# A change to a kernel

A Trainium2 kernel in raw Bass. Each change is traced through the code before it is run; then its result is given, and at the end why.

## The inputs

The reference program's inputs, by name, type and shape:

~~~text
dense_ctx: float32 [512, 16]
ids: int32 [512, 64]
tbl_0: float32 [1000, 16]
tbl_1: float32 [1250, 16]
tbl_2: float32 [125000, 16]
tbl_3: float32 [1000, 16]
tbl_4: float32 [12500, 16]
tbl_5: float32 [125000, 16]
tbl_6: float32 [1250, 16]
tbl_7: float32 [125000, 16]
tbl_8: float32 [125000, 16]
tbl_9: float32 [125000, 16]
tbl_10: float32 [12500, 16]
tbl_11: float32 [1000, 16]
tbl_12: float32 [125000, 16]
tbl_13: float32 [125000, 16]
tbl_14: float32 [125000, 16]
tbl_15: float32 [1000, 16]
tbl_16: float32 [12500, 16]
tbl_17: float32 [125000, 16]
tbl_18: float32 [1250, 16]
tbl_19: float32 [1250, 16]
tbl_20: float32 [1250, 16]
tbl_21: float32 [125000, 16]
tbl_22: float32 [1000, 16]
tbl_23: float32 [125000, 16]
tbl_24: float32 [125000, 16]
tbl_25: float32 [1250, 16]
tbl_26: float32 [125000, 16]
tbl_27: float32 [1250, 16]
tbl_28: float32 [1250, 16]
tbl_29: float32 [12500, 16]
tbl_30: float32 [12500, 16]
tbl_31: float32 [12500, 16]
tbl_32: float32 [12500, 16]
tbl_33: float32 [125000, 16]
tbl_34: float32 [12500, 16]
tbl_35: float32 [12500, 16]
tbl_36: float32 [1000, 16]
tbl_37: float32 [1250, 16]
tbl_38: float32 [1000, 16]
tbl_39: float32 [12500, 16]
tbl_40: float32 [1000, 16]
tbl_41: float32 [1250, 16]
tbl_42: float32 [1250, 16]
tbl_43: float32 [1000, 16]
tbl_44: float32 [1250, 16]
tbl_45: float32 [1250, 16]
tbl_46: float32 [12500, 16]
tbl_47: float32 [12500, 16]
tbl_48: float32 [1250, 16]
tbl_49: float32 [1000, 16]
tbl_50: float32 [1000, 16]
tbl_51: float32 [12500, 16]
tbl_52: float32 [12500, 16]
tbl_53: float32 [1000, 16]
tbl_54: float32 [1000, 16]
tbl_55: float32 [1000, 16]
tbl_56: float32 [1000, 16]
tbl_57: float32 [1250, 16]
tbl_58: float32 [1000, 16]
tbl_59: float32 [1000, 16]
tbl_60: float32 [1250, 16]
tbl_61: float32 [1250, 16]
tbl_62: float32 [1250, 16]
tbl_63: float32 [1250, 16]
W_top1: float32 [400, 512]
b_top1: float32 [512]
W_top2: float32 [512, 256]
b_top2: float32 [256]
W_top3: float32 [256, 1]
L0_rec_W0: float32 [128, 4096]
L0_rec_b0: float32 [128]
L0_rec_W1: float32 [128, 8192]
L0_rec_b1: float32 [128]
L0_rec_W2: float32 [128, 8192]
L0_rec_b2: float32 [128]
~~~

## The kernel

This version passes the check below. Parts that the changes do not touch are left out, as marked.

~~~python
from contextlib import ExitStack
import numpy as np
import concourse.bass as bass
from concourse import mybir
F32 = mybir.dt.float32
F32R = mybir.dt.float32r
I32 = mybir.dt.int32
ALU = mybir.AluOpType
ACT = mybir.ActivationFunctionType
AX = mybir.AxisListType
P = 128
BATCH, FIELDS, EMBED, HID, DENSE = 512, 64, 16, 128, 16
COLS = 512
CHUNK_B = COLS // EMBED
CHUNKS = BATCH // CHUNK_B
HALF_B = CHUNK_B // 2
SHIFTS = 8
PAIR_SHIFTS = 4
QUAD = 4
# ... lines 20 to 22 left out
TILE_B = HALF_ROWS // EMBED
HALVES, BANK_BLOCKS = 2, BLOCKS // 2
GRAM_BANKS = 2
X0_ROWS = 3 * FIELDS
X1_ROWS = HID + SHIFTS
L2_GROUPS = SHIFTS * SHIFTS // QUAD // QUAD
# ... lines 29 to 38 stand in the diff
COPIES = PAIR_SHIFTS + SHIFTS
LAND_SLOTS = 3
LANDED = 2 * 16
W2_PART = 16
F_BLOCK = 8
HALF_BLOCKS = FIELDS // F_BLOCK
GRAM_BLOCKS = 2 * HALF_BLOCKS
PLAIN_BLOCKS = W2_PART // F_BLOCK
# ... lines 47 to 53 stand in the diff
    return k % HALF_BLOCKS < PLAIN_BLOCKS
def splits_before(k):
    return sum(not is_plain(n) for n in range(k))
class Chunk:
    def __init__(self, n, r):
        self.n, self.r = n, r
        self.par = r % 2
    def plus(self, k):
        return Chunk(self.n, self.r + k)
    def is_(self, number):
        return isinstance(self.n, int) and 2 * self.n + self.r == number
    def count(self, per_chunk, more=0):
        if isinstance(self.n, int):
            return per_chunk * (2 * self.n + self.r) + more
        return self.n * (2 * per_chunk) + (per_chunk * self.r + more)
    def turn(self, per_turn, more=0):
        if isinstance(self.n, int):
            return per_turn * (self.n + self.r // 2) + more
        return self.n * per_turn + (per_turn * (self.r // 2) + more)
class Group:
    def __init__(self, chunk, j, k=None):
        self.chunk, self.j, self.k = chunk, j, k
        self.is_first = chunk.is_(0) and j == -1
        self.has_layer1 = not chunk.is_(CHUNKS - 1)
        self.is_layer1 = self.layer1_at(0)
    def count(self, per_group, more=0):
        return self.chunk.count(GROUPS * per_group, per_group * (1 + self.j) + more)
    def layer1_at(self, back):
        j = self.j - back
        return j in (-1, 0) if self.chunk.is_(0) else self.has_layer1 and j == 2
    def before(self):
        if self.chunk.is_(0):
            return 1 + self.j, min(1 + self.j, 2)
        return 1 + self.j, 1 + (self.has_layer1 and self.j > 2)
# ... lines 88 to 111 stand in the diff
        return self.count(QUAD, at + 1 - QUAD * back)
    def copies(self, more=0):
        return self.chunk.count(COPIES, PAIR_SHIFTS + self.k + more)
    def land_slot(self, n):
        return (PAIR_SHIFTS + self.k + n) % LAND_SLOTS
    def landed(self, n):
        return self.chunk.count(LANDED * COPIES // LAND_SLOTS, LANDED * ((PAIR_SHIFTS + self.k + n) // LAND_SLOTS + 1))
def layer1_group(c):
    if c.is_(0):
        return Group(c, -1, -PAIR_SHIFTS)
    if c.is_(1):
        return Group(c.plus(-1), 0, 0)
    return Group(c.plus(-1), 2, 4)
def layer2_group(c, i):
    if c.is_(0):
        return Group(c, i + 1, PAIR_SHIFTS + 2 * i)
    if i < 2 or c.is_(CHUNKS - 1):
        return Group(c, i, 2 * i)
    return Group(c, i + 1, PAIR_SHIFTS + 2 * i)
def build(nc, ids, field_info, tables, dense, w0a, w0b, w0a_split, w0b_split, w1, w1_split, w2, bias, wt1, wt1d, bt1, wt2, bt2, wt3, ident, mask, out):
    x0_scratch = nc.dram_tensor("x0_scratch", (CHUNKS, X0_ROWS, COLS), F32, kind="Internal").ap()
    x1_scratch = nc.dram_tensor("x1_scratch", (CHUNKS, X1_ROWS, COLS), F32, kind="Internal").ap()
    gram_scratch = nc.dram_tensor("gram_scratch", (HID, HALF_BLOCKS, 2 * CHUNKS, F_BLOCK * HALF_B), F32, kind="Internal").ap()
    with ExitStack() as ctx:
# ... lines 136 to 150 left out
        w0_sb = sb("w0_sb", [P, L1_PLAIN + 1, HID])
# ... lines 152 to 160 left out
        x0_shift = sb("x0_shift", [P, 2, SHIFTS, COLS])
        land = sb("land", [P, LAND_SLOTS, COLS])
        z_float = sb("z_float", [P, FLOAT_SLOTS, QUAD, COLS])
# ... lines 164 to 187 left out
        GRAM_BUFFERS = len(gram_buffers)
# ... lines 189 to 192 left out
        acc1 = ps("acc1", [P, COLS])
# ... lines 194 to 221 left out
        formed = sem("formed")
        halves_formed = sem("halves_formed")
        rounded = sem("rounded")
        halves_rounded = sem("halves_rounded")
        subtracted = sem("subtracted")
        halves_split = sem("halves_split")
        used = sem("used")
        half_used = sem("half_used")
# ... lines 230 to 239 left out
        def _(sp):
            def at(*offsets):
                return [x if isinstance(x, int) else sp.compute_val(x) for x in offsets]
            def wait_all(*waits):
                for s, value in [(s, at(value)[0]) for s, value in waits]:
# ... lines 245 to 248 left out
            sp.dma_start(w_whole[:, 0:L1_SPLIT, :], w0a_split).then_inc(w0_in, 16)
            sp.dma_start(w0b_split_stage, w0b_split).then_inc(w0_in, 16)
            sp.dma_start(w0_sb[:, :, :], w0a).then_inc(w0_in, 16)
            sp.dma_start(w0b_stage, w0b).then_inc(w0_in, 16)
            sp.dma_start(w_whole[:, L1_SPLIT:, :], w1_split).then_inc(w1_split_in, 16)
# ... lines 254 to 256 left out
            def store_x0(c):
                offsets = at(*(c.count(X0_ROWS * COLS, s * (COLS // 2)) for s in range(2)))
                wait_all((gathered[c.par], c.turn(16 * HALF_B, 16 * HALF_B)))
                for s in range(2):
                    src = emb[s * FIELDS:(s + 1) * FIELDS, c.par, :].rearrange("p (r n) -> p r n", r=1)
                    dst = bass.AP(x0_scratch.tensor, offsets[s],
                                  [[COLS, FIELDS], [FIELDS * COLS, 3], [1, COLS // 2]])
                    sp.dma_start(dst, src.to_broadcast([FIELDS, 3, COLS // 2])).then_inc(x0_stored[c.par], 16)
            def load_copies(c, first, end, loaded, *waits):
                offset, = at(c.count(X0_ROWS * COLS, first * SHIFTS * COLS))
                wait_all(*waits)
                sp.dma_start(x0_shift[:, c.par, first:end], bass.AP(
                    x0_scratch.tensor, offset,
                    [[COLS, P], [SHIFTS * COLS, end - first], [1, COLS]])).then_inc(loaded[c.par], 16)
# ... lines 271 to 277 stand in the diff
            def load_x0_base(c):
                if c.is_(0) or c.is_(1):
                    load_copies(c, 0, 1, x0_rest_loaded)
                else:
                    load_copies(c, 0, 1, x0_rest_loaded,
                                (x0_turned, c.count(1, -1)))
            def load_pair(c, m):
                g = layer1_group(c)
                offsets = at(*(c.count(X0_ROWS * COLS, (half * (FIELDS + PAIR_SHIFTS) + m) * COLS) for half in range(2)))
                slot = g.land_slot(m)
                waits = []
                if not (c.is_(0) and m < LAND_SLOTS):
                    waits.append((copied, g.copies(m - LAND_SLOTS + 1)))
                if m == LAND_SLOTS:
                    waits.append((squared, c.count(2, 2)))
                wait_all(*waits)
                for half in range(2):
                    sp.dma_start(land[half * FIELDS:(half + 1) * FIELDS, slot, :], bass.AP(
                        x0_scratch.tensor, offsets[half], [[COLS, FIELDS], [1, COLS]])).then_inc(landed[slot], 16)
            def store_x1(c):
                offsets = at(c.count(X1_ROWS * COLS), c.count(X1_ROWS * COLS, HID * COLS))
                wait_all((x1_ready, c.count(1, 1)))
                for offset, n in zip(offsets, (HID, SHIFTS)):
                    sp.dma_start(bass.AP(x1_scratch.tensor, offset, [[COLS, n], [1, COLS]]),
                                 x1[0:n, :]).then_inc(x1_stored, 16)
            def load_shift(c, i):
                g, n = layer2_group(c, i // 2), i % 2
                offset, = at(c.count(X1_ROWS * COLS, i * COLS))
                waits = [(copied, g.copies(n - LAND_SLOTS + 1))]
                if i == 0:
                    waits.append((x1_stored, c.count(32, 32)))
                wait_all(*waits)
                sp.dma_start(land[:, g.land_slot(n), :], bass.AP(
                    x1_scratch.tensor, offset, [[COLS, P], [1, COLS]])).then_inc(landed[g.land_slot(n)], LANDED)
# ... lines 312 to 318 left out
            def round_(c, near_end=False):
                prev, nxt = c.plus(-1), c.plus(1)
# ... lines 321 to 338 left out
            c0, c1 = Chunk(0, 0), Chunk(0, 1)
# ... lines 340 to 346 left out
            load_x0_base(c0)
            load_pair(c0, 3)
            store_x0(c1)
            load_x0(c1)
            for m in range(PAIR_SHIFTS):
                load_pair(c1, m)
            load_x0_rest(c1)
            store_x1(c0)
            load_x0_base(c1)
            for i in range(5):
                load_shift(c0, i)
            store_x1(c1)
            for t, s in ((bt1_sb[:, :], bt1), (bt2_sb[:, :], bt2), (wt3_sb[:, :], wt3)):
                sp.dma_start(t, s).then_inc(top_in, 16)
            for i in range(5, SHIFTS):
                load_shift(c0, i)
            for i in range(4):
                load_shift(c1, i)
            store_x0(c0.plus(2))
            round_(c1)
            with sp.Fori(0, (CHUNKS - 4) // 2) as n:
                round_(Chunk(n, 2))
                round_(Chunk(n, 3))
            end = Chunk(0, CHUNKS - 1)
            round_(end.plus(-1), near_end=True)
# ... lines 372 to 378 stand in the diff
            sp.dma_start(w2_parts[0], w2[:, 0:W2_PART, :]).then_inc(w2_in[0], 16)
            def load_gram(k):
                half, fb = k // HALF_BLOCKS, k % HALF_BLOCKS
                sp.dma_start(gram_buffers[k % GRAM_BUFFERS].rearrange("p c f b -> p (c f b)"), bass.AP(
                    gram_scratch.tensor, (fb * 2 + half) * CHUNKS * F_BLOCK * HALF_B,
                    [[2 * CHUNKS * FIELDS * HALF_B, HID], [1, CHUNKS * F_BLOCK * HALF_B]],
# ... lines 385 to 392 left out
            def load_w2(part, groups_used, units_used=0):
                sp.wait_ge(used, Group(end, groups_used).count(4, units_used))
# ... lines 395 to 397 left out
            store_gram(end.plus(-2), 1)
# ... lines 399 to 401 left out
            store_gram(end.plus(-1), 0)
            load_w2(3, 3, units_used=2)
            sp.wait_ge(copied, CHUNKS * COPIES)
            sp.dma_start(wt2_sb, wt2).then_inc(wt2_in, 16)
            sp.wait_ge(gram_stored, 2 * 16 * (CHUNKS - 2))
            sp.wait_ge(used, QUAD * ALL_GROUPS)
# ... lines 408 to 412 left out
            sp.wait_ge(x0_turned, CHUNKS)
# ... lines 414 to 419 left out
            sp.wait_ge(gram_stored, 2 * 16 * CHUNKS)
# ... lines 421 to 425 left out
            sp.wait_ge(x1_stored, 32 * CHUNKS)
        @block.gpsimd
        def _(pool):
# ... lines 429 to 431 left out
            def gather(c, js):
                for j in js:
                    pool.indirect_dma_start(
                        out=emb[:, c.par, j * EMBED:(j + 1) * EMBED], out_offset=None, in_=tables,
                        in_offset=bass.IndirectOffsetOnAxis(ap=rows_chunk[:, c.par, j:j + 1], axis=0),
                    ).then_inc(gathered[c.par], 16)
            def low_part(g, pos):
                slot = g.unit_slot(pos)
                pool.wait_ge(rounded, g.units((pos + 1) // 2))
                pool.tensor_tensor(z_lo[:, slot], z[:, slot], z_hi[:, slot].bitcast(F32),
                                   ALU.subtract).then_inc(subtracted, 1)
            def round_(c, look_up=True, groups=GROUPS):
# ... lines 444 to 450 stand in the diff
                        if look_up:
                            upto = -(-HALF_B * (2 * j + pos // 2 + 1) // (2 * groups))
                            gather(c.plus(2), range(done, upto))
                            done = upto
# ... lines 455 to 459 left out
            with pool.Fori(0, (CHUNKS - 4) // 2) as n:
                round_(Chunk(n, 2))
                round_(Chunk(n, 3))
            round_(Chunk(0, CHUNKS - 2), look_up=False)
            round_(Chunk(0, CHUNKS - 1), look_up=False, groups=L2_GROUPS)
        @block.vector
        def _(dve):
            dve.wait_ge(ids_in, 32)
            for part, cols in enumerate((slice(0, 2 * HALF_B), slice(2 * HALF_B, CHUNKS * HALF_B))):
# ... lines 469 to 476 left out
            w0_flat = w0_sb[:, :, :].rearrange("p t o -> p (t o)")
# ... lines 478 to 480 left out
            for k, cols in enumerate(PLAIN_PIECES):
                bank = stage[L1_PIECES + k][:, 0:cols.stop - cols.start]
                dve.wait_ge(w0_staged, L1_PIECES + k + 1)
                dve.tensor_tensor(w0_flat[:, cols], w0_flat[:, cols], bank, ALU.add).then_inc(w0_summed, 1)
            dve.memset(w_sq[FIELDS:P, 1, :].bitcast(F32), 0.0).then_inc(w_sq_split, 1)
            dve.wait_ge(w_sq_rounded, 1)
            dve.tensor_tensor(w_sq[0:FIELDS, 1, :], w0_sb[0:FIELDS, L1_PLAIN, :], w_sq[0:FIELDS, 0, :].bitcast(F32),
# ... lines 488 to 490 left out
                dve.tensor_tensor(piece(w_lo, k), stage_of(k), piece(w_hi, k).bitcast(F32),
                                  ALU.subtract).then_inc(w_split, 1)
            dve.wait_ge(const_in, 48)
            dve.tensor_scalar(bias3_sb[:, :], bias_sb[:, 2:3], float(EMBED), None, ALU.mult).then_inc(bias3_ready, 1)
# ... lines 495 to 512 stand in the diff
            def layer1(c, pos, half=None):
                g, pair = layer1_group(c), L1_PAIR[pos]
                if half != 1:
                    dve.wait_ge(copied, g.copies(pair + 1))
                if pair == 0:
                    dve.wait_ge(x0_loaded[c.par], c.turn(16, 16))
# ... lines 519 to 525 stand in the diff
                    dve.wait_ge(copied, g.copies(pos // 2 + 1))
                if i == 0 and pos == 1:
                    dve.wait_ge(x0_rest_loaded[c.par], c.turn(32, 32))
                tile = QUAD * (pos % 2)
                if half is None:
                    form(g, pos, pos // 2, x0_shift[:, c.par, tile:tile + QUAD])
                else:
                    form_half(g, half, pos // 2, x0_shift[:, c.par, tile + 2 * half:tile + 2 * half + 2])
# ... lines 534 to 543 left out
            def sum1(c):
                dve.wait_ge(x1_ready, c.count(1, 1))
                dve.tensor_reduce(sums[:, 0, bass.ds(c.count(CHUNK_B), CHUNK_B)],
                                  x1[:, :].rearrange("p (b d) -> p b d", d=EMBED), AX.X, ALU.add).then_inc(sum1_ready, 1)
            def sum2(c):
                dve.wait_ge(x2_ready, c.count(1, 1))
                dve.tensor_reduce(sums[:, 1, bass.ds(c.count(CHUNK_B), CHUNK_B)],
                                  x2[:, :].rearrange("p (b d) -> p b d", d=EMBED), AX.X, ALU.add).then_inc(sum2_ready, 1)
            def layer2_middle(c, i):
                layer2(c, i, 2, half=0)
                layer2(c, i, 3)
                split_half(layer2_group(c, i), 0)
                layer2(c, i, 2, half=1)
            def split_square(c):
# ... lines 558 to 568 stand in the diff
                layer2(c, 1, 1)
                split_half(layer2_group(c, 0), 1)
                sum1(c)
                layer2(c, 1, 0)
                form_blocks(prev)
# ... lines 574 to 586 stand in the diff
                layer2(c, 3, 0)
                layer2_middle(c, 3)
                layer2(nxt, 0, 1)
                split_half(layer2_group(c, 3), 1)
                layer2(nxt, 0, 0)
            c0, c1 = Chunk(0, 0), Chunk(0, 1)
# ... lines 593 to 610 stand in the diff
                layer2_middle(c0, i)
                after = (c0, i + 1) if i < L2_GROUPS - 1 else (c1, 0)
                layer2(*after, 1)
                split_half(layer2_group(c0, i), 1)
                layer2(*after, 0)
            round_(c1)
            with dve.Fori(0, (CHUNKS - 4) // 2) as n:
                round_(Chunk(n, 2))
                round_(Chunk(n, 3))
            end = Chunk(0, CHUNKS - 1)
            round_(end.plus(-1))
            prev = end.plus(-1)
            layer2_middle(end, 0)
            layer2(end, 1, 1)
            split_half(layer2_group(end, 0), 1)
            sum1(end)
            layer2(end, 1, 0)
            form_blocks(prev)
            layer2_middle(end, 1)
            layer2(end, 2, 1)
            split_half(layer2_group(end, 1), 1)
            sum2(prev)
            layer2(end, 2, 0)
            layer2_middle(end, 2)
            layer2(end, 3, 1)
            split_half(layer2_group(end, 2), 1)
            layer2(end, 3, 0)
            layer2_middle(end, 3)
            split_half(layer2_group(end, 3), 1)
            form_blocks(end)
            sum2(end)
            def split_w2(part):
                tiles = slice((part - 1) * W2_PART, part * W2_PART)
# ... lines 644 to 656 left out
        def _(act):
            def to_bank(g, n, bank, released=None):
                slot = g.land_slot(n)
                act.wait_ge(landed[slot], g.landed(n))
                if released is not None:
# ... lines 662 to 670 stand in the diff
                if not (c.is_(0) or c.is_(1)):
                    act.wait_ge(x0_stored[c.par], c.turn(32))
# ... lines 673 to 687 stand in the diff
                    act.wait_ge(used, layer1_group(c.plus(-1)).count(4, 3))
                    act.wait_ge(square_split, c.count(1))
                if not (c.is_(0) or c.is_(1)):
                    act.wait_ge(sum1_ready, c.count(1))
                    act.wait_ge(x1_stored, c.count(32))
                src = land[0:FIELDS, layer1_group(c).land_slot(0), :]
                act.activation(z_sq[0:FIELDS, :], src, ACT.Square).then_inc(squared, 1)
                act.activation(x1[0:FIELDS, :], src, ACT.Square).then_inc(squared, 1)
            def take_x1(c):
                act.wait_ge(used, layer1_group(c).count(4, 4))
# ... lines 698 to 702 left out
                act.activation(x1[:, :], acc1[:, :], ACT.Identity, bias=bias_sb[:, 0:1]).then_inc(x1_ready, 1)
            def take_x2(c):
                act.wait_ge(used, layer2_group(c, 3).count(4, 4))
# ... lines 706 to 714 left out
            def take_gram(c, half, bank):
                act.wait_ge(gram_done, c.count(HALVES, half + 1))
                if bank == 0 and not (c.is_(0) and half == 0):
                    act.wait_ge(gram_stored, c.count(32, 16 * half))
                act.activation(gram[:, :, :].rearrange("p f (k r b) -> p r k b f", k=BANK_BLOCKS, r=GRAM_BANKS)[:, bank],
                               gram_banks[bank].rearrange("p (k b f) -> p k b f", k=BANK_BLOCKS, f=FIELDS),
                               ACT.Copy).then_inc(gram_staged, 1)
            def round_(c, look_up=True):
                prev, nxt = c.plus(-1), c.plus(1)
                a, b, m, d, e, f = (layer2_group(c, 0), layer2_group(c, 1), layer1_group(nxt),
                                    layer2_group(c, 2), layer2_group(c, 3), layer2_group(nxt, 0))
                to_bank(b, 0, 0, released_by_layer2(a, 0))
                if look_up:
                    take_rows(c.plus(2))
                round_half(a, 0)
                take_x2(prev)
                round_unit(a, 3)
                round_half(a, 1)
                to_bank(b, 1, 1, released_by_layer2(a, 1))
                round_unit(b, 1)
                to_bank(m, 0, 0, released_by_layer2(b, 0))
                round_half(b, 0)
                take_x2t(prev)
                round_unit(b, 3)
# ... lines 739 to 751 stand in the diff
                round_half(d, 0)
                round_unit(d, 3)
                take_x1(nxt)
                take_gram(prev, 0, 1)
                round_half(d, 1)
                to_bank(e, 1, 1, released_by_layer2(d, 1))
                round_unit(e, 1)
                round_half(e, 0)
                to_bank(f, 0, 0, released_by_layer2(e, 0))
                round_unit(e, 3)
                take_gram(prev, 1, 0)
                round_half(e, 1)
                to_bank(f, 1, 1, released_by_layer2(e, 1))
                round_unit(f, 1)
                take_gram(prev, 1, 1)
            c0, c1 = Chunk(0, 0), Chunk(0, 1)
            g0, g1 = layer1_group(c0), layer1_group(c1)
            take_rows(c0)
            take_rows(c1)
            act.wait_ge(w0_in, 64)
            for k in range(L1_PIECES):
                act.activation(stage[k], w0b_split_flat[:, k * COLS:(k + 1) * COLS], ACT.Copy).then_inc(w0_staged, 1)
            for k, cols in enumerate(PLAIN_PIECES):
# ... lines 775 to 778 left out
            act.wait_ge(w0_summed, L1_PIECES + len(PLAIN_PIECES))
            act.activation(w_sq[:, 0, :], w0_sb[:, L1_PLAIN, :], ACT.Copy).then_inc(w_sq_rounded, 1)
            act.wait_ge(w1_split_in, 16)
            for k in range(L1_PIECES, SPLIT_PIECES):
                before = k - L1_PIECES
                if L1_PIECES <= before < len(stage):
                    act.wait_ge(w0_summed, before + 1)
                else:
                    act.wait_ge(w_split, before + 1 if before < L1_PIECES else k - len(stage) + 1)
                act.activation(stage_of(k), piece(w_whole, k), ACT.Copy)
                act.activation(piece(w_hi, k), piece(w_whole, k), ACT.Copy).then_inc(w_rounded, 1)
            to_bank(g0, 0, 0)
            to_bank(g0, 1, 1)
            square(c0)
            to_bank(g0, 2, 0, (formed, 1))
            round_unit(g0, 1)
# ... lines 795 to 811 stand in the diff
            round_unit(first, 1)
            for i in range(L2_GROUPS):
                g = layer2_group(c0, i)
                after = layer2_group(c0, i + 1) if i < L2_GROUPS - 1 else layer2_group(c1, 0)
                to_bank(after, 0, 0, released_by_layer2(g, 0))
                round_half(g, 0)
                round_unit(g, 3)
                if i == 0:
                    take_x1(c1)
                round_half(g, 1)
                to_bank(after, 1, 1, released_by_layer2(g, 1))
                round_unit(after, 1)
            round_(c1)
            with act.Fori(0, (CHUNKS - 4) // 2) as n:
                round_(Chunk(n, 2))
                round_(Chunk(n, 3))
            end = Chunk(0, CHUNKS - 1)
            prev = end.plus(-1)
            round_(prev, look_up=False)
            for i in range(L2_GROUPS):
                g = layer2_group(end, i)
                after = layer2_group(end, i + 1) if i < L2_GROUPS - 1 else None
                if after:
                    to_bank(after, 0, 0, released_by_layer2(g, 0))
                round_half(g, 0)
# ... lines 837 to 881 left out
            for m, bank in enumerate((acc1[:, :], operand[0][:, :], operand[1][:, :], z_ps[:, 0, :])):
                act.wait_ge(top1_done, m + 1)
                act.activation(h1[:, m, :], bank, ACT.Relu, bias=bt1_sb[:, m:m + 1]).then_inc(h1_ready, 1)
            for m, bank in enumerate((turn_gram_ps[:, :], x0t_ps[:, :, :].rearrange("p b f -> p (b f)"))):
                act.wait_ge(top2_done, m + 1)
                act.activation(h2[:, m, :], bank, ACT.Relu, bias=bt2_sb[:, m:m + 1]).then_inc(h2_ready, 1)
            act.wait_ge(top3_done, 1)
# ... lines 889 to 899 stand in the diff
                    mm = pe.matmul(acc[:, :], w[:, tile, :], zz[:, slot, q, :], start=False, stop=stop and n == 2)
                return mm
            def split_unit(g, pos, acc, tile0, stop=False):
                pe.wait_ge(subtracted, g.units((pos + 1) // 2))
# ... lines 904 to 914 stand in the diff
                if not c.is_(0):
                    pe.wait_ge(x1_ready, c.count(1))
                float_unit(g, acc1, w0_sb, 0, start=True)
                split_unit(g, 1, acc1, 0)
                pe.wait_ge(square_split, c.count(1, 1))
# ... lines 920 to 926 stand in the diff
                    tile0 = L1_SPLIT + (SPLIT_UNITS * i + pos - 1) * QUAD
                    if pos == 0:
                        if i == 0 and not c.is_(0):
                            pe.wait_ge(x2_ready, c.count(1))
                        float_unit(g, acc2, w1_sb, QUAD * i, start=i == 0)
                    elif pos == 2:
                        halves_unit(g, acc2, tile0)
                    else:
                        if i == L2_GROUPS - 1 and pos == 3 and not c.is_(0):
                            pe.wait_ge(gram_staged, c.count(BLOCKS))
                        split_unit(g, pos, acc2, tile0, stop=i == L2_GROUPS - 1 and pos == 3)
            def turn_x0(c):
                for b in range(BLOCKS):
                    t = pe.transpose(x0t_ps[:, b, :], x0_shift[:, c.par, 0, b * P:(b + 1) * P], ident_sb[:, :])
# ... lines 941 to 948 left out
            def gram_of(c, half):
# ... lines 950 to 954 left out
                for k in range(BANK_BLOCKS):
                    b = half * BANK_BLOCKS + k
                    for r in range(GRAM_BANKS):
                        rows = slice(r * HALF_ROWS, (r + 1) * HALF_ROWS)
                        mm = pe.matmul(gram_banks[r][:, k * TILE_B * FIELDS:(k + 1) * TILE_B * FIELDS],
                                       x2t[rows, b * P:(b + 1) * P],
                                       blocks[rows, b].rearrange("p b f -> p (b f)"), start=True, stop=True)
                mm.then_inc(gram_done, 1)
            def round_(c, last=False):
                prev = c.plus(-1)
# ... lines 965 to 975 left out
                layer2(c, 3, range(QUAD))
                turn_x0(c)
            c0 = Chunk(0, 0)
            pe.wait_ge(w0_summed, L1_PIECES + len(PLAIN_PIECES))
            pe.wait_ge(w_sq_split, 2)
            pe.wait_ge(w_split, L1_PIECES)
            layer1(c0)
            layer1(c0.plus(1))
# ... lines 984 to 986 left out
            for i in range(L2_GROUPS):
                layer2(c0, i, range(QUAD))
            turn_x0(c0)
            round_(c0.plus(1))
            with pe.Fori(0, (CHUNKS - 4) // 2) as n:
                round_(Chunk(n, 2))
                round_(Chunk(n, 3))
            end = Chunk(0, CHUNKS - 1)
            round_(end.plus(-1))
            round_(end, last=True)
            top_banks = (acc1[:, :], operand[0][:, :], operand[1][:, :], z_ps[:, 0, :])
            def top1_begin(m):
                pe.matmul(top_banks[m], wt1d_sb[:, m * P:(m + 1) * P], dense_sb, start=True, stop=False)
# ... lines 1000 to 1006 stand in the diff
                acc = z_ps[:, 1, half * half_b:(half + 1) * half_b]
                first, last = fb == 0, fb == HALF_BLOCKS - 1
                if is_plain(k):
                    pe.wait_ge(gram_loaded[k % GRAM_BUFFERS], 16 * (k // GRAM_BUFFERS + 1))
                    pe.wait_ge(w2_in[0], 16)
                    for f in range(F_BLOCK):
                        mm = pe.matmul(acc, w2_parts[0][:, fb * F_BLOCK + f, :], gram_buffers[k % GRAM_BUFFERS][:, :, f, :],
                                       start=first and f == 0, stop=False)
                else:
# ... lines 1016 to 1019 left out
                    for f in range(F_BLOCK):
                        tile = (fb - PLAIN_BLOCKS) * F_BLOCK + f
                        for m, (w, g) in enumerate(((w_hi, gram_hi), (w_hi, gram_lo), (w_lo, gram_hi))):
                            mm = pe.matmul(acc, w[:, tile, :], g[slot][:, :, f, :], start=False,
                                           stop=last and f == F_BLOCK - 1 and m == 2)
                mm.then_inc(gram_used, 1)
# ... lines 1026 to 1034 left out
            pe.wait_ge(sum2_ready, CHUNKS)
# ... lines 1036 to 1044 left out
            for m, bank in enumerate((turn_gram_ps[:, :], x0t_ps[:, :, :].rearrange("p b f -> p (b f)"))):
                for k in range(TOP1 // P):
                    if m == 0:
                        pe.wait_ge(h1_ready, k + 1)
                    mm = pe.matmul(bank, wt2_sb[:, k, m * P:(m + 1) * P], h1[:, k, :],
                                   start=k == 0, stop=k == TOP1 // P - 1)
                mm.then_inc(top2_done, 1)
            for k in range(TOP2 // P):
                pe.wait_ge(h2_ready, k + 1)
                mm = pe.matmul(acc2[0:1, :], wt3_sb[:, k:k + 1], h2[:, k, :], start=k == 0, stop=k == TOP2 // P - 1)
            mm.then_inc(top3_done, 1)
# ... lines 1056 to 1058 left out
def pair_fields():
    p, m, k = np.meshgrid(np.arange(P), np.arange(PAIR_SHIFTS), np.arange(1, 5), indexing="ij")
    f = (p + m + PAIR_SHIFTS * (p >= FIELDS)) % FIELDS
    g = (p + SHIFTS * k) % FIELDS
    return f.reshape(P, 16), g.reshape(P, 16)
def kernel(**inputs):
    import concourse.bacc as bacc
    from concourse.bass_utils import run_bass_kernel_spmd as run
    a = {k: np.asarray(v) for k, v in inputs.items()}
    table_list = [a[f"tbl_{f}"] for f in range(FIELDS)]
    sizes = np.array([t.shape[0] for t in table_list])
    first_row = np.concatenate([[0], np.cumsum(sizes)[:-1]])
    info = np.tile(np.stack([sizes, sizes - 1, first_row], axis=1), (2, 1)).astype(np.float32)
    ids = a["ids"].reshape(CHUNKS, 2, HALF_B, FIELDS).transpose(1, 3, 0, 2).reshape(P, CHUNKS * HALF_B)
# ... lines 1073 to 1075 left out
    pairs = w0[:, f * FIELDS + g].transpose(1, 2, 0).reshape(P, 1, QUAD, QUAD * HID)
    pairs_turned = w0[:, g * FIELDS + f].transpose(1, 2, 0)
    pairs_turned[once] = 0
    pairs_turned = pairs_turned.reshape(P, 1, QUAD, QUAD * HID)
    squares = np.zeros((P, HID), np.float32)
    squares[0:FIELDS] = squares[FIELDS:P] = w0[:, np.arange(FIELDS) * (FIELDS + 1)].T
    w1 = a["L0_rec_W1"][:, shift_rows().reshape(P, -1)].transpose(1, 2, 0).reshape(P, L2_GROUPS, QUAD, QUAD * HID)
# ... lines 1083 to 1091 stand in the diff
        "bt1": a["b_top1"].reshape(TOP1 // P, P).T, "wt2": a["W_top2"].reshape(TOP1 // P, P, TOP2).transpose(1, 0, 2),
        "bt2": a["b_top2"].reshape(TOP2 // P, P).T, "wt3": a["W_top3"].reshape(TOP2 // P, P).T,
        "ident": np.eye(P, dtype=np.float32),
# ... lines 1095 to 1101 stand in the diff
    build(nc, out=out, **aps)
    got = run(nc, [{f"in_{k}": v for k, v in arrays.items()}], core_ids=[0])
    return got.results[0]["out_y"]
~~~

## The check

Each version is built for the chip and then run in the instruction-level simulator with its race detector on. The run must end, and the outputs must be finite and agree with the reference within bounds. A version can fail by a data race, a semaphore race, a deadlock, NaN or inf, wrong values, a read of memory that it has not written, or a refusal by the build. The simulator fills memory that was never written with NaN and refuses most reads of bytes that still belong to an earlier tile.

## Change 1, to the kernel above

~~~diff
--- before.py
+++ after.py
@@ -29,10 +29,10 @@
 GROUPS = 1 + L2_GROUPS
 ALL_GROUPS = CHUNKS * GROUPS
 SPLIT_UNITS = 3
-L1_SPLIT = 2 * QUAD
+L1_SPLIT = SPLIT_UNITS * QUAD
 L2_SPLIT = L2_GROUPS * SPLIT_UNITS * QUAD
 SPLIT_TILES = L1_SPLIT + L2_SPLIT
-L1_PLAIN, L2_PLAIN = 2 * QUAD, L2_GROUPS * QUAD
+L1_PLAIN, L2_PLAIN = QUAD, L2_GROUPS * QUAD
 FLOAT_SLOTS, UNIT_SLOTS = 2, 3
 HALVES_SLOT = UNIT_SLOTS
 L1_PAIR = {1: 0, 0: 1, 2: 2, 3: 3}
@@ -47,7 +47,7 @@
 TOP1, TOP2 = 512, 256
 PIECE = COLS // HID
 L1_PIECES, SPLIT_PIECES = L1_SPLIT // PIECE, SPLIT_TILES // PIECE
-PLAIN_PIECES = (slice(0, COLS), slice(COLS, 2 * COLS), slice(2 * COLS, (L1_PLAIN + 1) * HID))
+PLAIN_PIECES = (slice(0, COLS), slice(COLS, (L1_PLAIN + 1) * HID))
 def piece(weights, k):
     return weights[:, k * PIECE:(k + 1) * PIECE, :].rearrange("p t o -> p (t o)")
 def is_plain(k):
@@ -88,24 +88,29 @@
     def units(self, more=0):
         groups, layer1 = self.before()
         return self.chunk.count(2 * GROUPS - 1, 2 * groups - layer1 + more)
+    def products(self, more=0):
+        groups, layer1 = self.before()
+        return self.chunk.count(3 * GROUPS - 1, 3 * groups - layer1 + more)
+    def halves(self, more=0):
+        groups, layer1 = self.before()
+        return self.chunk.count(2 * GROUPS + 2, 2 * groups + 2 * layer1 + more)
+    def halves_units(self, more=0):
+        groups, layer1 = self.before()
+        return self.chunk.count(GROUPS + 1, groups + layer1 + more)
     def unit_slot(self, pos):
         groups, layer1 = self.before()
         return (2 * groups - layer1 + pos // 3) % UNIT_SLOTS
-    def float_slot(self, pos):
+    def float_slot(self):
         groups, layer1 = self.before()
-        return (groups + layer1 + pos // 3) % FLOAT_SLOTS
+        return (GROUPS * self.chunk.par + groups) % FLOAT_SLOTS
     def unit_freed(self, pos):
         past = [(0, 1)] if pos == 3 else []
         for back in range(1, 4):
             past += [(back, 1)] if self.layer1_at(back) else [(back, 3), (back, 1)]
         back, at = past[UNIT_SLOTS - 1]
         return self.freed(back, at)
-    def float_freed(self, pos):
-        past = [(0, 0)] if pos == 3 else []
-        for back in range(1, 4):
-            past += [(back, 3), (back, 0)] if self.layer1_at(back) else [(back, 0)]
-        back, at = past[FLOAT_SLOTS - 1]
-        return self.freed(back, at)
+    def float_freed(self):
+        return self.freed(FLOAT_SLOTS, 0)
     def freed(self, back, at):
         if self.chunk.is_(0) and self.j - back < -1:
             return None
@@ -271,7 +276,7 @@
             def load_x0(c):
                 waits = [(x0_stored[c.par], c.turn(32, 32))]
                 if not (c.is_(0) or c.is_(1)):
-                    waits.append((halves_formed, Group(c.plus(-2), 4).count(2, 2)))
+                    waits.append((halves_formed, Group(c.plus(-2), 4).halves(2)))
                 load_copies(c, 1, 5, x0_loaded, *waits)
             def load_x0_rest(c):
                 load_copies(c, 5, SHIFTS, x0_rest_loaded)
@@ -372,7 +377,7 @@
             for par in range(2):
                 sp.wait_ge(x0_stored[par], 16 * CHUNKS)
             sp.dma_start(dense_sb, dense).then_inc(top_in, 16)
-            sp.wait_ge(halves_formed, Group(end.plus(-1), 4).count(2, 2))
+            sp.wait_ge(halves_formed, Group(end.plus(-1), 4).halves(2))
             sp.wait_ge(x0_turned, CHUNKS - 1)
             sp.dma_start(wt1_sb, wt1).then_inc(top_in, 16)
             sp.dma_start(wt1d_sb, wt1d).then_inc(top_in, 16)
@@ -444,7 +449,7 @@
                 done = 0
                 for j in range(groups):
                     for pos in (1, 3):
-                        if not (pos == 3 and Group(c, j).is_layer1):
+                        if pos == 1 or not Group(c, j).is_layer1:
                             low_part(Group(c, j), pos)
                         if look_up and done == 0:
                             begin_gathers(c.plus(2))
@@ -495,18 +500,18 @@
             def times(bank, tiles, x0_tiles):
                 return operand[bank][:, :].rearrange("p (q n) -> p q n", q=1).to_broadcast([P, tiles, COLS]), x0_tiles
             def form(g, pos, bank, x0_tiles):
-                is_float = pos == 0 or pos == 3 and g.is_layer1
-                freed = g.float_freed(pos) if is_float else g.unit_freed(pos)
+                freed = g.unit_freed(pos) if pos else g.float_freed()
                 if freed is not None:
                     dve.wait_ge(used, freed)
-                out = z_float[:, g.float_slot(pos)] if is_float else z[:, g.unit_slot(pos)]
+                out = z[:, g.unit_slot(pos)] if pos else z_float[:, g.float_slot()]
                 dve.tensor_tensor(out, *times(bank, QUAD, x0_tiles), ALU.mult).then_inc(formed, 1)
-            def form_half(g, half, bank, x0_tiles):
-                if not g.is_first or half:
-                    dve.wait_ge(halves_split, g.count(2, half))
+            def form_half(g, half, bank, x0_tiles, pos=2):
+                n = 2 * (pos - 2) + half
+                if not g.is_first or n:
+                    dve.wait_ge(halves_split, g.halves(n))
                 dve.tensor_tensor(z_ps[:, :, :], *times(bank, 2, x0_tiles), ALU.mult).then_inc(halves_formed, 1)
-            def split_half(g, half):
-                dve.wait_ge(halves_rounded, g.count(2, half + 1))
+            def split_half(g, half, pos=2):
+                dve.wait_ge(halves_rounded, g.halves(2 * (pos - 2) + half + 1))
                 tiles = slice(2 * half, 2 * half + 2)
                 dve.tensor_tensor(z_lo[:, HALVES_SLOT, tiles], z_ps[:, :, :],
                                   z_hi[:, HALVES_SLOT, tiles].bitcast(F32), ALU.subtract).then_inc(halves_split, 1)
@@ -519,7 +524,7 @@
                 if half is None:
                     form(g, pos, pair % 2, x0_shift[:, c.par, 1:5])
                 else:
-                    form_half(g, half, pair % 2, x0_shift[:, c.par, 1 + 2 * half:3 + 2 * half])
+                    form_half(g, half, pair % 2, x0_shift[:, c.par, 1 + 2 * half:3 + 2 * half], pos)
             def layer2(c, i, pos, half=None):
                 g = layer2_group(c, i)
                 if pos in (1, 2) and half != 1:
@@ -558,11 +563,13 @@
                 dve.wait_ge(squared, c.count(2, 2))
                 dve.tensor_tensor(z_sq[FIELDS:P, :], x1[0:FIELDS, :], z_sq[0:FIELDS, :].bitcast(F32),
                                   ALU.subtract).then_inc(square_split, 1)
-            def layer1_middle(c):
-                layer1(c, 2, half=0)
-                layer1(c, 3)
-                split_half(layer1_group(c), 0)
-                layer1(c, 2, half=1)
+            def layer1_middle(c, *between):
+                g = layer1_group(c)
+                for n, (pos, half) in enumerate(((2, 0), (2, 1), (3, 0), (3, 1))):
+                    layer1(c, pos, half=half)
+                    if n < len(between):
+                        between[n]()
+                    split_half(g, half, pos)
             def round_(c):
                 prev, nxt = c.plus(-1), c.plus(1)
                 layer2_middle(c, 0)
@@ -574,13 +581,9 @@
                 layer2_middle(c, 1)
                 layer1(nxt, 1)
                 split_half(layer2_group(c, 1), 1)
-                sum2(prev)
                 layer1(nxt, 0)
-                split_square(nxt)
-                layer1_middle(nxt)
-                layer2(c, 2, 1)
-                split_half(layer1_group(nxt), 1)
-                layer2(c, 2, 0)
+                layer1_middle(nxt, lambda: split_square(nxt), lambda: sum2(prev),
+                              lambda: layer2(c, 2, 1), lambda: layer2(c, 2, 0))
                 layer2_middle(c, 2)
                 layer2(c, 3, 1)
                 split_half(layer2_group(c, 2), 1)
@@ -593,18 +596,13 @@
             g0 = layer1_group(c0)
             layer1(c0, 1)
             layer1(c0, 0)
-            split_square(c0)
             dve.wait_ge(rounded, 1)
             dve.tensor_tensor(z_lo[:, g0.unit_slot(1)], z[:, g0.unit_slot(1)], z_hi[:, g0.unit_slot(1)].bitcast(F32),
                               ALU.subtract).then_inc(subtracted, 1)
-            layer1_middle(c0)
-            split_half(g0, 1)
+            layer1_middle(c0, lambda: split_square(c0))
             layer1(c1, 1)
             layer1(c1, 0)
-            split_square(c1)
-            layer1_middle(c1)
-            split_half(layer1_group(c1), 1)
-            sum1(c0)
+            layer1_middle(c1, lambda: split_square(c1), lambda: sum1(c0))
             layer2(c0, 0, 1)
             layer2(c0, 0, 0)
             for i in range(L2_GROUPS):
@@ -662,9 +660,9 @@
                     act.wait_ge(*released)
                 act.activation(operand[bank][:, :], land[:, slot, :], ACT.Copy).then_inc(copied, 1)
             def released_by_layer2(g, bank):
-                return (formed, g.count(3, 2)) if bank == 0 else (halves_formed, g.count(2, 2))
+                return (formed, g.products(2)) if bank == 0 else (halves_formed, g.halves(2))
             def released_by_layer1(g, bank):
-                return (halves_formed, g.count(2, 2)) if bank == 0 else (formed, g.count(3, 3))
+                return halves_formed, g.halves(2 + 2 * bank)
             def take_rows(c):
                 if c.is_(0) or c.is_(2):
                     act.wait_ge(rows_ready, 1 if c.is_(0) else 2)
@@ -673,15 +671,17 @@
                     act.sem_inc(rows_free, 1)
                 act.activation(rows_chunk[:, c.par, :], rows[:, bass.ds(c.count(HALF_B), HALF_B)], ACT.Copy).then_inc(rows_copied, 1)
             def round_unit(g, pos):
-                act.wait_ge(formed, g.count(3, pos))
+                act.wait_ge(formed, g.products(pos))
                 act.activation(z_hi[:, g.unit_slot(pos)], z[:, g.unit_slot(pos)], ACT.Copy).then_inc(rounded, 1)
-            def round_half(g, half):
-                act.wait_ge(halves_formed, g.count(2, half + 1))
-                if not g.is_first:
+            def round_half(g, half, pos=2):
+                act.wait_ge(halves_formed, g.halves(2 * (pos - 2) + half + 1))
+                if not (g.is_first and pos == 2):
                     if half == 0:
-                        act.wait_ge(half_used, g.count(1))
+                        act.wait_ge(half_used, g.halves_units(pos - 2))
+                    elif pos == 3:
+                        act.wait_ge(used, g.count(4, 3))
                     else:
-                        act.wait_ge(used, g.count(4, -1))
+                        act.wait_ge(used, g.count(4, 0 if g.layer1_at(1) else -1))
                 act.activation(z_hi[:, HALVES_SLOT, 2 * half:2 * half + 2], z_ps[:, :, :], ACT.Copy).then_inc(halves_rounded, 1)
             def square(c):
                 if not c.is_(0):
@@ -739,13 +739,15 @@
                 square(nxt)
                 round_half(b, 1)
                 to_bank(m, 1, 1, released_by_layer2(b, 1))
-                to_bank(m, 2, 0, (formed, m.count(3, 1)))
+                to_bank(m, 2, 0, (formed, m.products(1)))
                 round_unit(m, 1)
-                to_bank(m, 3, 1, (formed, m.count(3, 2)))
+                to_bank(m, 3, 1, (formed, m.products(2)))
                 round_half(m, 0)
                 to_bank(d, 0, 0, released_by_layer1(m, 0))
                 round_half(m, 1)
+                round_half(m, 0, 3)
                 to_bank(d, 1, 1, released_by_layer1(m, 1))
+                round_half(m, 1, 3)
                 round_unit(d, 1)
                 take_gram(prev, 0, 0)
                 to_bank(e, 0, 0, released_by_layer2(d, 0))
@@ -795,17 +797,21 @@
             to_bank(g0, 3, 1, (formed, 2))
             round_half(g0, 0)
             round_half(g0, 1)
+            round_half(g0, 0, 3)
+            round_half(g0, 1, 3)
             take_rows(c0.plus(2))
             to_bank(g1, 0, 0, released_by_layer1(g0, 0))
             to_bank(g1, 1, 1, released_by_layer1(g0, 1))
             square(c1)
             act.wait_ge(const_in, 48)
-            to_bank(g1, 2, 0, (formed, g1.count(3, 1)))
+            to_bank(g1, 2, 0, (formed, g1.products(1)))
             round_unit(g1, 1)
             take_x1(c0)
-            to_bank(g1, 3, 1, (formed, g1.count(3, 2)))
+            to_bank(g1, 3, 1, (formed, g1.products(2)))
             round_half(g1, 0)
             round_half(g1, 1)
+            round_half(g1, 0, 3)
+            round_half(g1, 1, 3)
             first = layer2_group(c0, 0)
             to_bank(first, 0, 0, released_by_layer1(g1, 0))
             to_bank(first, 1, 1, released_by_layer1(g1, 1))
@@ -889,11 +895,11 @@
             act.activation(y_sb, acc2[0:1, :], ACT.Copy).then_inc(y_ready, 1)
         @block.tensor
         def _(pe):
-            def float_unit(g, acc, weights, tile0, pos=0, start=False, stop=False):
-                pe.wait_ge(formed, g.count(3, 2 if pos == 0 else 3))
+            def float_unit(g, acc, weights, tile0, start=False):
+                pe.wait_ge(formed, g.products(2))
                 for q in range(QUAD):
-                    mm = pe.matmul(acc[:, :], weights[:, tile0 + q, :], z_float[:, g.float_slot(pos), q, :],
-                                   start=start and q == 0, stop=stop and q == QUAD - 1)
+                    mm = pe.matmul(acc[:, :], weights[:, tile0 + q, :], z_float[:, g.float_slot(), q, :],
+                                   start=start and q == 0, stop=False)
                 mm.then_inc(used, 1)
             def split_tile(acc, tile, slot, q, stop):
                 for n, (w, zz) in enumerate(((w_hi, z_hi), (w_hi, z_lo), (w_lo, z_hi))):
@@ -904,11 +910,11 @@
                 for q in range(QUAD):
                     mm = split_tile(acc, tile0 + q, g.unit_slot(pos), q, stop and q == QUAD - 1)
                 mm.then_inc(used, 1)
-            def halves_unit(g, acc, tile0):
+            def halves_unit(g, acc, tile0, pos=2, stop=False):
                 for half, done in enumerate((half_used, used)):
-                    pe.wait_ge(halves_split, g.count(2, half + 1))
+                    pe.wait_ge(halves_split, g.halves(2 * (pos - 2) + half + 1))
                     for q in (2 * half, 2 * half + 1):
-                        mm = split_tile(acc, tile0 + q, HALVES_SLOT, q, False)
+                        mm = split_tile(acc, tile0 + q, HALVES_SLOT, q, stop and q == QUAD - 1)
                     mm.then_inc(done, 1)
             def layer1(c):
                 g = layer1_group(c)
@@ -920,7 +926,7 @@
                 for part in range(2):
                     pe.matmul(acc1[:, :], w_sq[:, part, :], z_sq[:, :], start=False, stop=False)
                 halves_unit(g, acc1, QUAD)
-                float_unit(g, acc1, w0_sb, QUAD, pos=3, stop=True)
+                halves_unit(g, acc1, 2 * QUAD, pos=3, stop=True)
             def layer2(c, i, positions):
                 g = layer2_group(c, i)
                 for pos in positions:
@@ -1000,7 +1006,7 @@
                 pe.matmul(top_banks[m], wt1_sb[:, 0, m * P:(m + 1) * P], sums[:, 0, :], start=False, stop=False)
             pe.wait_ge(top_in, 6 * 16)
             pe.wait_ge(sum1_ready, CHUNKS)
-            pe.wait_ge(halves_split, 2 * ALL_GROUPS)
+            pe.wait_ge(halves_split, 2 * (ALL_GROUPS + CHUNKS))
             half_b = BATCH // 2
             def layer3(k):
                 half, fb = k // HALF_BLOCKS, k % HALF_BLOCKS
@@ -1083,9 +1089,9 @@
     w2 = a["L0_rec_W2"].reshape(HID, HID, FIELDS).transpose(1, 2, 0)
     arrays = {
         "ids": ids, "field_info": info, "tables": np.concatenate(table_list, axis=0), "dense": a["dense_ctx"].T,
-        "w0a": np.concatenate([pairs[:, :, [1, 3]].reshape(P, -1), squares], axis=1).reshape(P, L1_PLAIN + 1, HID),
-        "w0b": np.concatenate([pairs_turned[:, :, [1, 3]].reshape(P, -1), np.zeros_like(squares)], axis=1),
-        "w0a_split": pairs[:, :, [0, 2]].reshape(P, L1_SPLIT, HID), "w0b_split": pairs_turned[:, :, [0, 2]].reshape(P, L1_SPLIT, HID),
+        "w0a": np.concatenate([pairs[:, :, 1].reshape(P, -1), squares], axis=1).reshape(P, L1_PLAIN + 1, HID),
+        "w0b": np.concatenate([pairs_turned[:, :, 1].reshape(P, -1), np.zeros_like(squares)], axis=1),
+        "w0a_split": pairs[:, :, [0, 2, 3]].reshape(P, L1_SPLIT, HID), "w0b_split": pairs_turned[:, :, [0, 2, 3]].reshape(P, L1_SPLIT, HID),
         "w1": w1[:, :, 0].reshape(P, L2_PLAIN, HID), "w1_split": w1[:, :, 1:].reshape(P, L2_SPLIT, HID), "w2": w2,
         "bias": np.stack([a["L0_rec_b0"], a["L0_rec_b1"], a["L0_rec_b2"]], axis=1),
         "wt1": a["W_top1"][0:3 * HID].reshape(3, P, TOP1).transpose(1, 0, 2), "wt1d": a["W_top1"][3 * HID:],
@@ -1095,7 +1101,7 @@
         "mask": (np.arange(P)[:, None] % HALF_ROWS // EMBED == np.arange(TILE_B)[None, :]).astype(np.float32),
     }
     arrays = {k: np.ascontiguousarray(v) for k, v in arrays.items()}
-    nc = bacc.Bacc("TRN2", target_bir_lowering=False, num_devices=1, dynamic_dma_scratch_size=8192)
+    nc = bacc.Bacc("TRN2", target_bir_lowering=False, num_devices=1, dynamic_dma_scratch_size=4096)
     aps = {k: nc.dram_tensor(f"in_{k}", v.shape, mybir.dt.from_np(v.dtype), kind="ExternalInput").ap()
            for k, v in arrays.items()}
     out = nc.dram_tensor("out_y", (BATCH, 1), F32, kind="ExternalOutput").ap()
~~~

### Trace

1. Hunks in order.
   - Constants: `L1_SPLIT` 8 to 12, `L1_PLAIN` 8 to 4. This moves `w_hi`, `w_lo`, `w_whole`, `w0_sb` and the piece counts.
   - `PLAIN_PIECES`: three slices become two.
   - `Group`: new counters `products`, `halves`, `halves_units`; `float_slot` and `float_freed` lose `pos`.
   - SP: two `halves_formed` thresholds. Pool: a rewritten condition.
   - DVE: `form` goes by `pos` alone, `form_half` and `split_half` take `pos`; `layer1_middle` forms four halves through `z_ps`; `split_square`, `sum1` and `sum2` move.
   - ACT: thresholds on `formed`, `halves_formed`, `half_used` and `used`; four added `round_half` calls of pos 3, two at start and two in the round per chunk.
   - PE: pos 3 of layer 1 becomes a `halves_unit`; the final `halves_split` total changes.
   - Host: quads regrouped; DMA scratch 8192 to 4096.

2. Counters. There are 16 chunks and `GROUPS` is 5. Chunk 0 holds j = -1..4 (two layer-1 groups), chunks 1..14 hold j = 0..4 with j = 2 layer 1, and chunk 15 holds j = 0..3. Per layer-1 group the code now increments `formed` twice, `halves_formed` four times, `half_used` twice and `used` four times. Per layer-2 group it is 3, 2, 1 and 4.
   At chunk 1, j = 0, `products()` = 14+3-1 = 16, and the real count is 2*2+4*3 = 16. `halves()` = 12+2+2 = 16, and the real count is 2*4+4*2 = 16. `halves_units()` = 6+1+1 = 8, real 4+4. For chunk 1, j = 3: `halves` = 12+8+4 = 24, real 16+2+2+4 = 24. All agree.

3. Does the last total agree? `2 * (ALL_GROUPS + CHUNKS)` = 2*96 = 192. There are 16 layer-1 groups with 4 and 64 layer-2 groups with 2: 64+128 = 192. PE can pass it, and not early.

4. Float slots. There is one float product per group. `(GROUPS * par + groups) % 2` is the parity of the global group number, because 5 times the chunk number has the chunk's parity. `freed(2, 0)` gives 4*idx-7, which is the pos 0 use of the group two back, the slot's former user. For chunk 0, j = -1 and 0, it is None. Unit slots still advance by one per layer-1 group: pos 3 took no unit slot before either, and `unit_freed` is not called for it.

5. `z_ps` is one two-bank buffer. Can ACT read while DVE writes the next half? `split_half` waits `halves_rounded` for its own n, and the next `form_half` waits `halves_split` for the same n. For pos 3, half 0, n = 2, the wait is `halves(2)`, which the second split supplies. In `layer1_middle` each form is followed by its split, so the reader is finished before the next writer.

6. `z_hi[:, HALVES_SLOT]` is now refilled within one group, the most exposed reuse.
   - Pos 3 half 0 waits `half_used >= halves_units(1)`: PE has used pos 2 half 0 of this group.
   - Pos 3 half 1 waits `used >= count(4, 3)`: float, pos 1 and pos 2 are done. In the first group this is 3.
   - The next group's half 0 waits `halves_units(0)`, which includes pos 3's half 0. Its half 1 waits `count(4, 0)`, since `layer1_at(1)` is true at chunk 0 j = 0, 1 and later at j = 3.
   - After layer 2, -1 stops at pos 2, the last user of the slot.
   `z_lo` is written only after `halves_rounded`, so it inherits these waits.

7. Operand banks. `L1_PAIR` sends pos 1 and 2 to bank 0, pos 0 and 3 to bank 1. `released_by_layer1` waits `halves(2)` for bank 0 and `halves(4)` for bank 1, the last forms that read each. In layer 2, bank 0 waits `products(2)` (pos 1 and 0), and bank 1 waits `halves(2)`, issued after pos 3 on DVE's in-order queue.
   Does `load_x0` still free the shift tiles? It waits for the last half of j = 4 two chunks back, later than every form there. The wt1 load uses the same threshold on `end.plus(-1)`.

8. Deadlock at start. ACT: pairs 0 and 1, `square(c0)`, pair 2 after `formed` 1, `round_unit`, pair 3 after `formed` 2, then four half roundings. DVE: form pos 1 and 0, low part, form (2,0), `split_square(c0)` with squares already issued, then split and form alternately. PE needs `formed` 2, `subtracted` 1, `square_split` 1 and `halves_split` 1 and 2, then supplies `half_used` 1 and `used` 3 that ACT wants for pos 3. None of these waits on `take_rows` of chunk 2.
   For c1, `take_x1(c0)` precedes pair 3 and the half roundings. DVE reaches `split_square(c1)` after form (2,0), whose pair 2 is copied before `take_x1`. So even if the omitted lines of `take_x1` wait for that square, it arrives. `sum1(c0)` comes after the first split, for which `take_x1(c0)` has already been issued.

9. Deadlock in a middle round. ACT rounds (2,0), copies d pair 0 after `halves(2)`, rounds (2,1), (3,0), copies d pair 1 after `halves(4)`, and rounds (3,1). DVE forms (2,0), splits the square, splits; forms (2,1), `sum2(prev)`, splits; forms (3,0), `layer2(c, 2, 1)`, splits; forms (3,1), `layer2(c, 2, 0)`, splits. The copy for `layer2(c, 2, 1)` is issued before rounding (2,1). Its slot wait, `freed(2, 1)`, is an old PE use.
   New is that ACT waits for PE's pos 2 of m before `take_gram(prev, 0, 0)`. PE's round order (lines 965 to 975) is left out. A `gram_of(prev, 1)` placed before `layer1(nxt)` and needing staging would close a cycle; the printed lines do not show one.
   `round_half(d, 0)` needs PE's pos 3 half 0, fed before it.

10. Weights. `pairs[:, :, 1]` is pos 0's quad, at `w0_sb` tile 0, and `L1_PLAIN` = 4 indexes the squares. `[0, 2, 3]` puts pos 1 at tile 0, pos 2 at 4 and pos 3 at 8, matching `0`, `QUAD`, `2 * QUAD`. Plain slices cover 5*128 = 640 columns as 512+128. PE waits for three split pieces first.
   Stage banks: 2+3 before, 3+2 now, five either way. Later pieces are still 12. With five banks, k = 3..5 wait `w_split` 1..3, k = 6, 7 wait `w0_summed` 4, 5, and k = 8 waits `w_split` 4, the reader of piece 3. `stage_of` itself is left out.

11. PE accumulation: acc1 starts at the float unit. The stop now falls on the last pos 3 tile through `stop and q == QUAD - 1` with n == 2; half 0 never has q = 3. `used` 3 still follows the square matmuls, so `square` overwrites `z_sq` safely.

12. Space. `w_hi` and `w_lo` gain 2048 bytes each, `w0_sb` loses 2048, and the scratch returns 4096. Whether `w_whole` and the w0b stages are aliases is left out, so no total can be formed. Even a separate `w_whole` would make the growth 4096, matched by the scratch. On the smaller scratch, the Trainium skill says too many descriptors for the Pool queue's carveout can hang; each gather moves only 128 rows, but the skill gives no limit for 4096.

13. Weighing. No printed counter, reuse or order fails. The riskiest new access is the second filling of `z_hi[:, HALVES_SLOT]` within a layer-1 group, closed by `act.wait_ge(half_used, g.halves_units(pos - 2))` and `act.wait_ge(used, g.count(4, 3))`. What remains is unseen: PE's round order, a stale threshold in an omitted part, and allocation or the descriptor scratch. The forecast is a pass.

Verdict before the run: it passes the check (chance of passing: 82 in 100).

### Result

The version passed the check.

## Why change 1 passed

A near version failed with a data race:

~~~text
RaceCondition: Single-core race (core 0)
WRITE(z_float) without proper synchronization with prior op READ(z_float) which is PE instruction #205, but this WRITE is only synchronized with PE instructions through #204.
Prior Instruction I-3401 :  PE Matmult wait:S[formed]>=15 out=[dt.float32@acc2_set:[[512, 128], [1, 512]]] in=[dt.float32@z_float_set+2048:[[4096, 128], [1, 512]], dt.float32@w1_sb_set+1536:[[2048, 128], [1, 128]]] start_tensor_calc=False stop_tensor_calc=False tile_size=(128, 128) tile_position=(0, 0) 
[cut]
~~~

From that version to this one:

~~~diff
--- before.py
+++ after.py
@@ -103,5 +103,5 @@
     def float_slot(self):
         groups, layer1 = self.before()
-        return groups % FLOAT_SLOTS
+        return (GROUPS * self.chunk.par + groups) % FLOAT_SLOTS
     def unit_freed(self, pos):
         past = [(0, 1)] if pos == 3 else []
~~~

The easiest place to break is the `z_float` rotation where one chunk ends and the next begins. `float_freed` waits on `freed(FLOAT_SLOTS, 0)`, the float product two groups back, so the slot must alternate by global group number, `5 * chunk + groups`. `(GROUPS * self.chunk.par + groups) % FLOAT_SLOTS` does this, since five times the chunk number has the chunk's parity.

The near version used `groups % FLOAT_SLOTS`. Chunk 0, j = 4 has `groups` 5, and chunk 1, j = 0 has `groups` 1, so neighbouring groups 5 and 6 both took slot 1. Group 6 waits for `used` >= 4*6-7 = 17, which covers group 4 only.

The message agrees. Its read waits for `formed` >= 15, which is `products(2)` at group 5 (15-2+2). It reads `z_float_set+2048`, slot 1, and `w1_sb_set+1536`, tile 12, hence i = 3 of chunk 0. The writer is not named; likely it is group 6's float form, synchronised only through PE instruction #204 and not through #205, the read. Here group 6 takes slot 0, last used by group 4.

The deciding rule comes from the code: where the release count is what orders the reuse, it must cover the last earlier user of the slot that the slot index picks. What the near version would do on a chip was not run.

The trace in hindsight. The forecast was right. Step 4 decided it: it derived the global parity, which the near version lacks, and showed that `4*idx-7`, which both versions wait for, names the same slot's former user. Step 13 ranked the `HALVES_SLOT` reuse as riskiest; step 6 closes that, and step 5 closes the reuse of `z_ps`.

Step 1 is false: "four added `round_half` calls of pos 3, two at start". Six are added: two for `g0`, two for `g1`, two for `m` in the round. Steps 8 and 9 do not depend on that total.

Step 9 left PE's round order open, step 10 assumed five stage banks with `stage_of` unseen, and step 12 could form no space total. The pass settles these for the build and the simulator; whether the smaller descriptor scratch suffices on a chip stays open.

To carry over. When a change alters how often a rotating buffer is used per group, recompute the slot of neighbouring uses across the chunk boundary and check that the release count covers that slot's last reader.
